# A change to a kernel

A Trainium2 kernel in raw Bass. Each change is traced through the code before it is run; then its result is given, and at the end why.

## The inputs

The reference program's inputs, by name, type and shape:

~~~text
L0_attn_u: float32 [4, 512, 128]
L0_attn_in_proj_w: float32 [560, 128]
L0_attn_conv_w: float32 [128, 1, 4]
L0_attn_conv_b: float32 [128]
L0_attn_out_proj_w: float32 [128, 144]
L0_attn_ln_g: float32 [128]
L0_attn_ln_b: float32 [128]
L0_attn_gn_g: float32 [128]
L0_attn_gn_b: float32 [128]
L0_attn_A_log: float32 [128, 16]
L0_attn_D: float32 [128]
L0_ffn_centroids: float32 [16, 128]
L0_ffn_expert_biases: float32 [16]
L0_ffn_Wr: float32 [16, 128, 128]
L0_ffn_br: float32 [16, 128]
L0_ffn_Ws: float32 [2, 128, 128]
L0_ffn_bs: float32 [2, 128]
~~~

## The kernel

This version passes the check below. Parts that the changes do not touch are left out, as marked.

~~~python
from contextlib import ExitStack
import numpy as np
import concourse.bass as bass
from concourse import mybir
F32 = mybir.dt.float32
BF16 = mybir.dt.bfloat16
ALU = mybir.AluOpType
ACT = mybir.ActivationFunctionType
AX = mybir.AxisListType.X
B, L, D = 4, 512, 128
DS, KW, GN = 16, 4, 8
E = 16
TT = L // 128
NI = D // DS
NG = D // NI
NQ = 4
SP3 = 3
RING = 2 * NQ
DRING = 4
EPS = 1e-5
XP = L + KW - 1
C_ID, C_AVG, C_Y, C_S, C_B, C_G, C_END = np.cumsum([0, 128, 128, NQ * 32, 32, NQ * NI, E]).tolist()
W_DT, W_X, W_Z, W_SBC, W_CEN, W_END = np.cumsum([0] + [D] * 4 + [E]).tolist()
O_RES, O_Y, O_S, O_END = np.cumsum([0] + [D] * 3).tolist()
(V_CW, V_CB, V_LG, V_LB, V_GG, V_GB, V_D, V_BS, V_A, V_EB, V_END) = np.cumsum(
    [0, KW, 1, 1, 1, 1, 1, 1, 2, NG, E]).tolist()
def mamba_moe(nc, x, xT, const, vec, w_in, w_out, w_r, w_s, b_r, out, dt_moved, u_moved):
    with ExitStack() as ctx:
        def sb(name, shape, dt=F32):
            return ctx.enter_context(nc.sbuf_tensor(name, shape, dt))
        def pb(name):
            return ctx.enter_context(nc.psum_tensor(name, [128, L], F32))
        def sem(name):
            return ctx.enter_context(nc.semaphore(name))
        cst = sb("cst", [128, C_END])
        vecs = sb("vecs", [128, V_END])
        win = sb("win", [128, W_END])
        wout = sb("wout", [128, O_END])
        wr = sb("wr", [128, E, D])
        ws = sb("ws", [128, 2, D])
# ... lines 41 to 55 left out
        def v(i, n=1):
            return vecs[:, i:i + n]
        x_tok = sb("x_tok", [128, B * TT, D])
        x_ch = sb("x_ch", [128, B * L])
        xn_ch = sb("xn_ch", [128, B * L])
        h_ch = sb("h_ch", [128, B * L])
# ... lines 62 to 64 left out
        zs = sb("zs", [128, 2 * L])
        sgs = sb("sgs", [128, 2 * L])
        b_row = sb("b_row", [128, 2 * L])
        c_row = sb("c_row", [128, 2 * L])
# ... lines 69 to 86 left out
        sx_t = sb("sx_t", [128, L]); zl = sb("zl", [128, L]); sz_t = sb("sz_t", [128, L]); sg_t = sb("sg_t", [128, L])
        fv = sb("fv", [128, L]); sf_t = sb("sf_t", [128, L]); gf = sb("gf", [128, L])
        yv = sb("yv", [128, L]); sv = sb("sv", [128, L]); yn = sb("yn", [128, L]); yg = sb("yg", [128, L])
        gst = sb("gst", [128, 6]); gmv = sb("gmv", [128, 2]); gm = sb("gm", [128, 2])
        dm = sb("dm", [128, 1]); dm2 = sb("dm2", [128, 1]); gvar = sb("gvar", [128, 1]); gr = sb("gr", [128, 1])
        ga = sb("ga", [128, 1]); gma = sb("gma", [128, 1]); gc = sb("gc", [128, 1])
        o1 = sb("o1", [128, L]); o3 = sb("o3", [128, L])
        da = sb("da", [128, DRING, L])
        dbu = sb("dbu", [128, 2, L])
        hs = sb("hs", [128, RING, L])
        hc = sb("hc", [128, RING, L])
        xg = sb("xg", [128, 2, L])
        da_ps = pb("da_ps")
        u_ps = [pb("u_ps0"), pb("u_ps1")]
        g_ps = [pb("g_ps0")]*2
        f_ps = pb("f_ps")
        y_ps = pb("y_ps")
        s_ps = pb("s_ps")
        work = pb("work")
        work_b = work[:, :].bitcast(BF16)
        def bank(n, first):
            return first if isinstance(n, int) and n == 0 else work
        sxv, szv, sfv, sgv = sx_t[:, :], sz_t[:, :], sf_t[:, :], sg_t[:, :]
        names = """
        cst_in vec_in win_in wout_in wr_in ws_in br_in x0_in x_in xch_in
        set_dve set_act set_pool consts_ready
        ln_stats ln_mv ln1_log ln1_rstd ln1_shift xn_tok_rdy ln2_log ln2_rstd ln2_shift xh_tok_rdy
        pe_xn xn_ch_rdy pe_h h_ch_rdy
        pe_score rt_sc rt_mx rt_scm rt_exp rt_sum rt_rcp rt_pr rt_top rt_top2 rt_rest rt_gate rt_hi rt_res rt_mid rt_lo
        pe_gparts g_parts_rdy br_hi br_mid br_lo br_left
        pe_dt sp_pos sp_abs sp_exp sp_ln dtv_rdy pe_x xpad_rdy cv_a cv_b cv_c cv_rdy sx_e sx_l sx_rdy xc_rdy uv_rdy
        dt_hi dt_res dt_mid dt_lo u_hi u_res u_mid u_lo dt_parts_out u_parts_out dt_parts_rdy u_parts_rdy
        pe_z zl_rdy sz_e sz_l sz_rdy zs_rdy pe_sg sg_e sg_l sgs_rdy bc_rows_rdy b_row_rdy c_row_rdy
        dt_bc da_rdy u_bc dbu_rdy scan_done hc_rdy means_done sums_done
        g_bc xg_rdy ffn_done
        fv_rdy sf_e sf_l sf_rdy gf_rdy yv_rdy sv_rdy gn_stats gn_mv pe_gmu gn_mu gn_dm gn_dm2 pe_gvar gn_var
        gn_log gn_rstd gn_a gn_ma gn_c yn_rdy yg_rdy pe_out o1_rdy o2_rdy o3_rdy out_done
        """.split()
        S = {n: sem(n) for n in names}
        def cols(b):
            return bass.ts(b, L)
        def slot(b):
            return bass.ts(b % 2, L)
        def stepno(b, g):
            return b * NG + (g + 1)
        def ahead(b, g, k):
            return (b, g + k) if g + k < NG else (b + 1, g + k - NG)
        def isfirst(b):
            return isinstance(b, int) and b == 0
        def wait_apart(eng, *pairs):
            pairs = [(name, val if isinstance(val, int) else eng.compute_val(val)) for name, val in pairs]
            eng.wait_ge(S["set_dve"], 1)
            for name, val in pairs:
                eng.wait_ge(S[name], val)
        block = ctx.enter_context(nc.Block())
        @block.sync
        def _(eng):
            eng.dma_start(x_tok[:, 0:TT, :], x[0].rearrange("(t p) d -> p t d", p=128)).then_inc(S["x0_in"], 16)
            eng.dma_start(vecs[:, :], vec).then_inc(S["vec_in"], 16)
            eng.dma_start(cst[:, :], const).then_inc(S["cst_in"], 16)
            eng.dma_start(win[:, :], w_in).then_inc(S["win_in"], 16)
            eng.dma_start(ws[:, :, :], w_s).then_inc(S["ws_in"], 16)
            for b in range(1, B):
                eng.dma_start(x_tok[:, b * TT:(b + 1) * TT, :],
                              x[b].rearrange("(t p) d -> p t d", p=128)).then_inc(S["x_in"], 16)
            eng.dma_start(wr[:, :, :], w_r).then_inc(S["wr_in"], 16)
            eng.dma_start(br[:, :], b_r).then_inc(S["br_in"], 16)
            eng.dma_start(wout[:, :], w_out).then_inc(S["wout_in"], 16)
            eng.dma_start(x_ch[:, :], xT).then_inc(S["xch_in"], 16)
            def parts_out(n, src, moved, out_rdy, parts):
                for s, part in enumerate(parts):
                    wait_apart(eng, (part, n + 1))
                    eng.dma_start(moved[:, 32 * s:32 * s + 32, cols(n)], src[:, s, :]).then_inc(S[out_rdy], 16)
            def parts_in(n, dst, moved, out_rdy, rdy):
                wait_apart(eng, (out_rdy, 16 * SP3 * (n + 1)))
                eng.dma_start(dst[:, :, slot(n)], moved[:, :, cols(n)].rearrange("j r t -> r j t")).then_inc(S[rdy], 16)
            def bc_spread(n):
                wait_apart(eng, ("bc_rows_rdy", n + 1))
                for dst, lo, rdy in ((b_row, 16, "b_row_rdy"), (c_row, 48, "c_row_rdy")):
                    eng.dma_start(dst[:, slot(n)], bc_rows[lo:lo + DS, :].unsqueeze(1).to_broadcast(
                        [DS, NI, L])).then_inc(S[rdy], 16)
            DT = ("dt_hi", "dt_mid", "dt_lo")
            U = ("u_hi", "u_mid", "u_lo")
            def moves(n):
                if isfirst(n):
                    bc_spread(n)
                parts_out(n, dt3, dt_moved, "dt_parts_out", DT)
                if not isfirst(n):
                    bc_spread(n)
                parts_in(n, dt_parts, dt_moved, "dt_parts_out", "dt_parts_rdy")
                parts_out(n, u3, u_moved, "u_parts_out", U)
                parts_in(n, u_parts, u_moved, "u_parts_out", "u_parts_rdy")
            def store(b):
                wait_apart(eng, ("o3_rdy", b + 1))
                eng.dma_start(out[:, cols(b)], o3[:, :]).then_inc(S["out_done"], 16)
            moves(0)
            moves(1)
            with eng.Fori(1, B - 1) as b:
                moves(b + 1)
                store(b - 1)
            store(B - 2)
            store(B - 1)
            eng.wait_ge(S["out_done"], 16 * B)
        @block.vector
        def _(dve):
            def inc(ins, name):
                ins.then_inc(S[name], 1)
            dve.memset(eps_t[:, :], EPS)
            dve.memset(eps2_t[:, :], EPS * EPS)
            dve.memset(one_t[:, :], 1.0)
            dve.memset(top2[:, :, :], -1.0)
            inc(dve.memset(xpad[:, :].rearrange("p (b t) -> p b t", b=B)[:, :, 0:KW - 1], 0.0), "set_dve")
            def ln_stats(k, lo, hi):
                for t in range(lo * TT, hi * TT):
                    last = dve.bn_stats(st1[:, t, :], x_tok[:, t, :])
                inc(last, "ln_stats")
                wait_apart(dve, ("ln_stats", k))
                for t in range(lo * TT, hi * TT):
                    last = dve.bn_aggr(mv1[:, t, :], st1[:, t, :])
                inc(last, "ln_mv")
            def shifts(k, lo, hi):
                tok = slice(lo * TT, hi * TT)
                dve.wait_ge(S["ln_mv"], k)
                for r, nm, rdy, done in ((r1, nm1, "ln1_rstd", "ln1_shift"), (r2, nm2, "ln2_rstd", "ln2_shift")):
                    dve.wait_ge(S[rdy], k)
                    inc(dve.scalar_tensor_tensor(nm[:, tok], mv1[:, tok, 0], -1.0, r[:, tok], ALU.mult, ALU.mult), done)
            def bc_e(t2):
                return t2[:, :].unsqueeze(2).to_broadcast([128, TT, E])
            def rt1(n):
                dve.wait_ge(S["pe_score"], n + 1)
                inc(dve.tensor_tensor(sc[:, :, :], bank(n, s_ps)[:, 0:TT * E].rearrange("p (t e) -> p t e", e=E),
                                      v(V_EB, E).unsqueeze(1).to_broadcast([128, TT, E]), ALU.add), "rt_sc")
            def rt2(n):
                dve.wait_ge(S["rt_sc"], n + 1)
                inc(dve.tensor_reduce(mx[:, :], sc[:, :, :], AX, ALU.max), "rt_mx")
            def rt3(n):
                dve.wait_ge(S["rt_mx"], n + 1)
                inc(dve.tensor_tensor(scm[:, :, :], sc[:, :, :], bc_e(mx), ALU.subtract), "rt_scm")
            def rt4(n):
                dve.wait_ge(S["rt_exp"], n + 1)
                inc(dve.tensor_reduce(sm[:, :], se[:, :, :], AX, ALU.add), "rt_sum")
            def rt5(n):
                dve.wait_ge(S["rt_sum"], n + 1)
                inc(dve.reciprocal(rs[:, :], sm[:, :]), "rt_rcp")
            def rt6(n):
                dve.wait_ge(S["rt_rcp"], n + 1)
                inc(dve.tensor_tensor(pr[:, :, :], se[:, :, :], bc_e(rs), ALU.mult), "rt_pr")
# ... lines 234 to 238 left out
            def rt8(n):
                dve.wait_ge(S["rt_top"], n + 1)
                inc(dve.tensor_copy(top2[:, :, 0:2], top8[:, :, 0:2]), "rt_top2")
# ... lines 242 to 246 left out
            def rt10(n):
                dve.wait_ge(S["rt_rest"], n + 1)
                inc(dve.tensor_tensor(gate[:, :, :], pr[:, :, :], rest[:, :, :], ALU.subtract), "rt_gate")
            def rt11(n):
                dve.wait_ge(S["rt_gate"], n + 1)
                if not isfirst(n):
                    dve.wait_ge(S["pe_gparts"], n)
                inc(dve.tensor_copy(gate3[:, :, 0, :], gate[:, :, :]), "rt_hi")
            def rt12(n):
                dve.wait_ge(S["rt_hi"], n + 1)
                inc(dve.tensor_tensor(gres[:, :, :], gate[:, :, :], gate3[:, :, 0, :], ALU.subtract), "rt_res")
            def rt13(n):
                dve.wait_ge(S["rt_res"], n + 1)
                inc(dve.tensor_copy(gate3[:, :, 1, :], gres[:, :, :]), "rt_mid")
            def rt14(n):
                dve.wait_ge(S["rt_mid"], n + 1)
                inc(dve.tensor_tensor(gate3[:, :, 2, :], gres[:, :, :], gate3[:, :, 1, :], ALU.subtract), "rt_lo")
            def conv(n, k):
                src = xpad[:, bass.ds(n * XP + k, L)]
                dve.wait_ge(S[("cv_a", "cv_b", "cv_c")[k - 1]], n + 1)
                if k == 3 and not isfirst(n):
                    dve.wait_ge(S["xc_rdy"], n)
                a, b = (cv0, cv1) if k % 2 else (cv1, cv0)
                inc(dve.scalar_tensor_tensor(b[:, :], src, v(V_CW + k), a[:, :], ALU.mult, ALU.add),
                    ("cv_b", "cv_c", "cv_rdy")[k - 1])
            def inputs(b, g):
                dve.wait_ge(S["u_bc"], stepno(b, g))
                if g == 0:
                    dve.wait_ge(S["b_row_rdy"], 16 * (b + 1))
                if not (isfirst(b) and g < 2):
                    dve.wait_ge(S["scan_done"], stepno(b, g) - 2)
                inc(dve.tensor_tensor(dbu[:, g % 2, :], u_ps[g % 2][:, :], b_row[:, slot(b)], ALU.mult), "dbu_rdy")
            def scan(b, g):
                dve.wait_ge(S["da_rdy"], stepno(b, g))
                dve.wait_ge(S["dbu_rdy"], stepno(b, g))
                if not (isfirst(b) and g < RING):
                    dve.wait_ge(S["hc_rdy"], stepno(b, g) - RING)
                    dve.wait_ge(S["sums_done"], b * NQ + g // NQ - 1)
                inc(dve.tensor_tensor_scan(hs[:, g % RING, :], da[:, g % DRING, :], dbu[:, g % 2, :], 0.0,
                                           ALU.mult, ALU.add), "scan_done")
            def gated(b, e):
                dve.wait_ge(S["g_bc"], stepno(b, e))
                if not (isfirst(b) and e < 2):
                    dve.wait_ge(S["ffn_done"], stepno(b, e) - 2)
                inc(dve.tensor_tensor(xg[:, e % 2, :], g_ps[e % 2][:, :], xn_ch[:, cols(b)], ALU.mult), "xg_rdy")
            def y_sum(b):
                dve.wait_ge(S["sums_done"], NQ * b + NQ)
                dve.wait_ge(S["xc_rdy"], b + 1)
                if not isfirst(b):
                    dve.wait_ge(S["yn_rdy"], b)
                inc(dve.scalar_tensor_tensor(yv[:, :], xc[:, slot(b)], v(V_D), y_ps[:, :], ALU.mult, ALU.add), "yv_rdy")
            def s_sum(b):
                dve.wait_ge(S["means_done"], NQ * b + NQ)
                dve.wait_ge(S["sgs_rdy"], b + 1)
                if not isfirst(b):
                    dve.wait_ge(S["pe_out"], b)
                inc(dve.tensor_tensor(sv[:, :], s_ps[:, :], sgs[:, slot(b)], ALU.mult), "sv_rdy")
            def gn1(b):
                dve.wait_ge(S["yv_rdy"], b + 1)
                inc(dve.bn_stats(gst[:, :], yv[:, :]), "gn_stats")
            def gn2(b):
                wait_apart(dve, ("gn_stats", b + 1))
                inc(dve.bn_aggr(gmv[:, :], gst[:, :]), "gn_mv")
            def gn3(b):
                dve.wait_ge(S["pe_gmu"], b + 1)
                inc(dve.tensor_copy(gm[:, :], y_ps[:, 0:2]), "gn_mu")
            def gn4(b):
                dve.wait_ge(S["gn_mu"], b + 1)
                inc(dve.tensor_tensor(dm[:, :], gmv[:, 0:1], gm[:, 0:1], ALU.subtract), "gn_dm")
                dve.wait_ge(S["gn_dm"], b + 1)
                inc(dve.tensor_tensor(dm2[:, :], dm[:, :], dm[:, :], ALU.mult), "gn_dm2")
            def gn5(b):
                dve.wait_ge(S["pe_gvar"], b + 1)
                inc(dve.tensor_tensor(gvar[:, :], y_ps[:, 0:1], gm[:, 1:2], ALU.add), "gn_var")
            def gn6(b):
                dve.wait_ge(S["gn_rstd"], b + 1)
                inc(dve.tensor_tensor(ga[:, :], gr[:, :], v(V_GG), ALU.mult), "gn_a")
                dve.wait_ge(S["gn_a"], b + 1)
                inc(dve.tensor_tensor(gma[:, :], gm[:, 0:1], ga[:, :], ALU.mult), "gn_ma")
                dve.wait_ge(S["gn_ma"], b + 1)
                inc(dve.tensor_tensor(gc[:, :], v(V_GB), gma[:, :], ALU.subtract), "gn_c")
            def plus_u(b):
                dve.wait_ge(S["pe_out"], b + 1)
                if not isfirst(b):
                    dve.wait_ge(S["o3_rdy"], b)
                inc(dve.tensor_tensor(o1[:, :], work[:, :], xn_ch[:, cols(b)], ALU.add), "o1_rdy")
            def sequence(b, before, after):
                n = b + 1
                for g in range(NG):
                    if g < NG - 1 or after:
                        inputs(*ahead(b, g, 1))
                    if before:
                        if g == 2:
                            s_sum(b - 1)
                        if g == 3:
                            gn1(b - 1)
                        if g == 4:
                            gn2(b - 1)
                        if g == 5:
                            gn3(b - 1)
                        if g == 6:
                            gn5(b - 1)
                        if g == 7:
                            gn6(b - 1)
                    if after:
                        if g == 5:
                            conv(n, 2)
                        if g == 6:
                            conv(n, 3)
                            rt1(n)
                        if g == 9:
                            rt4(n)
                        if g == 10:
                            rt7(n)
                        if g == 11:
                            rt10(n)
                        if g == 12:
                            rt13(n)
                    scan(b, g)
                    if before:
                        if g == 5:
                            gn4(b - 1)
                    if after:
                        if g == 4:
                            conv(n, 1)
                        if g == 6:
                            rt2(n)
                        if g == 9:
                            rt5(n)
                        if g == 10:
                            rt8(n)
                        if g == 11:
                            rt11(n)
                        if g == 12:
                            rt14(n)
                    gated(b, g)
                    if before:
                        if g == 2:
                            y_sum(b - 1)
                        if g == 11:
                            plus_u(b - 1)
                    if after:
                        if g == 6:
                            rt3(n)
                        if g == 9:
                            rt6(n)
                        if g == 10:
                            rt9(n)
                        if g == 11:
                            rt12(n)
            dve.wait_ge(S["x0_in"], 16)
            ln_stats(1, 0, 1)
            dve.wait_ge(S["vec_in"], 16)
            dve.tensor_tensor(bias_sh[:, :], v(V_BS), v(V_BS + 1), ALU.add).then_inc(S["set_dve"], 1)
            dve.wait_ge(S["cst_in"], 16)
            dve.tensor_copy(sel_ch[:, :, :, :], cst[:, C_B:C_B + NQ * NI].rearrange(
                "p (q i) -> p q i", q=NQ).unsqueeze(2).to_broadcast([128, NQ, DS, NI]))
            dve.tensor_copy(ident_b[:, :], ident).then_inc(S["consts_ready"], 1)
            shifts(1, 0, 1)
            for t in range(TT):
                last = dve.tensor_scalar(xh_tok[:, t, :], x_tok[:, t, :], mv1[:, t, 0:1], r2[:, t:t + 1],
                                         ALU.subtract, ALU.mult)
            inc(last, "xh_tok_rdy")
            dve.wait_ge(S["x_in"], 16 * (B - 1))
            ln_stats(2, 1, B)
# ... lines 412 to 421 left out
            dve.wait_ge(S["ws_in"], 16)
            dve.tensor_tensor(wsum[:, :], ws[:, 0, :], ws[:, 1, :], ALU.add).then_inc(S["set_dve"], 1)
            dve.wait_ge(S["set_dve"], 3)
            dve.scalar_tensor_tensor(wsum[:, :], wsum[:, :], 0.5, ident, ALU.mult, ALU.add).then_inc(
                S["consts_ready"], 1)
            dve.tensor_scalar(bias_sh[:, :], bias_sh[:, :], 0.5, None, ALU.mult).then_inc(S["set_dve"], 1)
            conv(0, 1)
            conv(0, 2)
# ... lines 430 to 441 left out
            dve.wait_ge(S["xc_rdy"], 1)
            inc(dve.tensor_tensor(uv[:, :], dtv[:, :], xc[:, 0:L], ALU.mult), "uv_rdy")
            rt5(0)
            dve.wait_ge(S["uv_rdy"], 1)
# ... lines 446 to 449 left out
            rt7(0)
            dve.wait_ge(S["u_res"], 1)
            inc(dve.tensor_copy(u3[:, 1, :], ur[:, :]), "u_mid")
            rt8(0)
            dve.wait_ge(S["u_mid"], 1)
            inc(dve.tensor_tensor(u3[:, 2, :], ur[:, :], u3[:, 1, :], ALU.subtract), "u_lo")
            for rt in (rt9, rt10, rt11, rt12, rt13, rt14):
                rt(0)
            shifts(2, 1, B)
            inputs(0, 0)
            sequence(0, False, True)
            with dve.Fori(1, B - 1) as b:
                sequence(b, True, True)
            sequence(B - 1, True, False)
            b = B - 1
            for piece in (s_sum, y_sum, gn1, gn2, gn3, gn4, gn5, gn6, plus_u):
                piece(b)
        @block.scalar
        def _(act):
            def go(name, dst, src, func, **kw):
                act.activation(dst, src, func, **kw).then_inc(S[name], 1)
            def sigmoid(part, n, names, t, src):
                if part == 0:
                    go(names[0], t, src, ACT.Exp, scale=-1.0)
                elif part == 1:
                    act.wait_ge(S[names[0]], n + 1)
                    go(names[1], t, t, ACT.Ln, bias=one_t[:, :])
                else:
                    act.wait_ge(S[names[1]], n + 1)
                    go(names[2], src, t, ACT.Exp, scale=-1.0)
            def rstd(n, need, mid, done, var, t):
                act.wait_ge(S[need], n + 1)
                go(mid, t, var, ACT.Ln, bias=eps_t[:, :])
                act.wait_ge(S[mid], n + 1)
                go(done, t, t, ACT.Exp, scale=-0.5)
# ... lines 485 to 490 left out
            def ln1(n):
                act.wait_ge(S["ln1_shift"], 1 if isfirst(n) else 2)
                if not isfirst(n):
                    act.wait_ge(S["pe_xn"], n)
                normed(xn_tok, n, r1, nm1, "xn_tok_rdy")
            def ln2(n):
                act.wait_ge(S["ln2_shift"], 1 if isfirst(n) else 2)
                if not isfirst(n):
                    act.wait_ge(S["pe_h"], n)
                normed(xh_tok, n, r2, nm2, "xh_tok_rdy")
            def xn_out(n):
                act.wait_ge(S["pe_xn"], n + 1)
                act.activation(xn_now[:, :], work[:, :], ACT.Copy)
                go("xn_ch_rdy", xn_ch[:, cols(n)], work[:, :], ACT.Copy)
            def h_out(n):
                act.wait_ge(S["pe_h"], n + 1)
                go("h_ch_rdy", h_ch[:, cols(n)], bank(n, g_ps[0])[:, :], ACT.Identity, scale=v(V_LG), bias=v(V_LB))
# ... lines 508 to 513 left out
            def sp_2(n):
                act.wait_ge(S["sp_abs"], n + 1)
                go("sp_exp", sp[:, :], sp[:, :], ACT.Exp, scale=-1.0)
            def sp_3(n):
                act.wait_ge(S["sp_exp"], n + 1)
                go("sp_ln", sp[:, :], sp[:, :], ACT.Ln, bias=one_t[:, :])
# ... lines 520 to 528 left out
            def f_out(b):
                act.wait_ge(S["ffn_done"], stepno(b, E - 1))
                act.wait_ge(S["set_dve"], 4)
                if not isfirst(b):
                    act.wait_ge(S["gf_rdy"], b)
                go("fv_rdy", fv[:, :], f_ps[:, :], ACT.Identity, bias=bias_sh[:, :])
            SX = ("sx_e", "sx_l", "sx_rdy")
# ... lines 536 to 541 left out
            def zl_out(n):
                act.wait_ge(S["pe_z"], n + 1)
                if not isfirst(n):
                    act.wait_ge(S["zs_rdy"], n)
                go("zl_rdy", zl[:, :], work[:, :], ACT.Copy)
            def szp(part, n):
# ... lines 548 to 554 left out
            def sfp(part, b):
                if part == 0:
                    act.wait_ge(S["fv_rdy"], b + 1)
                    if not isfirst(b):
                        act.wait_ge(S["gf_rdy"], b)
                sigmoid(part, b, ("sf_e", "sf_l", "sf_rdy"), sfv, fv[:, :] if part == 0 else sfv)
            def bc_out(n):
# ... lines 562 to 571 left out
            def part_mid(n, need, done, src, dst):
                act.wait_ge(S[need], n + 1)
                go(done, dst[:, 1, :], src[:, :], ACT.Copy)
            def rt_exp(n):
                act.wait_ge(S["rt_scm"], n + 1)
                go("rt_exp", se[:, :, :], scm[:, :, :], ACT.Exp)
            def g_parts_out(n):
                act.wait_ge(S["pe_gparts"], n + 1)
                go("g_parts_rdy", g_parts[:, slot(n)], work_b[0:SP3 * E, 0:L], ACT.Copy)
            def decay(b, g):
                act.wait_ge(S["dt_bc"], stepno(b, g))
                if not (isfirst(b) and g < DRING):
                    act.wait_ge(S["scan_done"], stepno(b, g) - DRING)
                go("da_rdy", da[:, g % DRING, :], da_ps[:, :], ACT.Exp, scale=a_neg[:, g:g + 1])
            def gn_apply(b):
                act.wait_ge(S["gn_c"], b + 1)
                act.wait_ge(S["yv_rdy"], b + 1)
                if not isfirst(b):
                    act.wait_ge(S["yg_rdy"], b)
                go("yn_rdy", yn[:, :], yv[:, :], ACT.Identity, scale=ga[:, :], bias=gc[:, :])
            def hi_dt(n):
                part_hi(n, "dtv_rdy", "dt_hi", dtv, dt3, "dt_parts_out")
            def hi_u(n):
                part_hi(n, "uv_rdy", "u_hi", uv, u3, "u_parts_out")
            def mid_dt(n):
                part_mid(n, "dt_res", "dt_mid", dtr, dt3)
            def mid_u(n):
                part_mid(n, "u_res", "u_mid", ur, u3)
# ... lines 600 to 608 left out
            def sequence(b, before, after):
                n = b + 1
                for g in range(NG):
                    if g < NG - 2 or after:
                        decay(*ahead(b, g, 2))
                    if after and g == 0:
                        ln1(n)
                    if before:
                        if g == 0:
                            f_out(b - 1)
                        if g == 2:
                            sfp(0, b - 1)
                            sfp(1, b - 1)
                            sfp(2, b - 1)
                        if g == 6:
                            rstd(b - 1, "gn_var", "gn_log", "gn_rstd", gvar[:, :], gr[:, :])
                        if g == 7:
                            gn_apply(b - 1)
                    if g == 5:
                        szp(0, b)
                        szp(1, b)
                        szp(2, b)
                    if after:
                        if g == 1:
                            ln2(n)
                            xn_out(n)
                        if g == 2:
                            h_out(n)
                        if g == 3:
                            x_out(n)
                            conv_0(n)
                        if g == 4:
                            sp_1(n)
                            sp_2(n)
                            sp_3(n)
                        if g == 6:
                            hi_dt(n)
                            sx(0, n)
                            sx(1, n)
                            sx(2, n)
                        if g == 7:
                            rt_exp(n)
                            bc_out(n)
                            sgp(0, n)
                            mid_dt(n)
                        if g == 8:
                            hi_u(n)
                        if g == 9:
                            mid_u(n)
                        if g == 10:
                            sgp(1, n)
                            sgp(2, n)
                        if g == 12:
                            zl_out(n)
                        if g == 13:
                            g_parts_out(n)
# ... lines 665 to 687 left out
            sgp(1, 0)
            zl_out(0)
            g_parts_out(0)
            act.wait_ge(S["set_act"], 2)
            decay(0, 0)
            decay(0, 1)
            sgp(2, 0)
            sequence(0, False, True)
            with act.Fori(1, B - 1) as b:
                sequence(b, True, True)
            sequence(B - 1, True, False)
            f_out(B - 1)
            for part in range(3):
                sfp(part, B - 1)
            rstd(B - 1, "gn_var", "gn_log", "gn_rstd", gvar[:, :], gr[:, :])
            gn_apply(B - 1)
        @block.gpsimd
        def _(pool):
            def tt(name, dst, a, b, op):
                pool.tensor_tensor(dst, a, b, op).then_inc(S[name], 1)
            def outputs(b, g):
                waits = [("scan_done", stepno(b, g))]
                if g == 0:
                    waits.append(("c_row_rdy", 16 * (b + 1)))
                if not (isfirst(b) and g < RING):
                    waits.append(("sums_done", b * NQ + g // NQ - 1))
                wait_apart(pool, *waits)
                tt("hc_rdy", hc[:, g % RING, :], hs[:, g % RING, :], c_row[:, slot(b)], ALU.mult)
            def softplus(n):
                wait_apart(pool, ("sp_pos", n + 1), ("sp_ln", n + 1),
                           *([] if isfirst(n) else [("u_lo", n)]))
                tt("dtv_rdy", dtv[:, :], spp[:, :], sp[:, :], ALU.add)
            def dt_split(n, k):
                pool.wait_ge(S[("dt_hi", "dt_mid")[k]], n + 1)
                if k == 0:
                    tt("dt_res", dtr[:, :], dtv[:, :], dt3[:, 0, :], ALU.subtract)
                else:
                    tt("dt_lo", dt3[:, 2, :], dtr[:, :], dt3[:, 1, :], ALU.subtract)
            def u_split(n, k):
                pool.wait_ge(S[("u_hi", "u_mid")[k]], n + 1)
                if k == 0:
                    tt("u_res", ur[:, :], uv[:, :], u3[:, 0, :], ALU.subtract)
                else:
                    tt("u_lo", u3[:, 2, :], ur[:, :], u3[:, 1, :], ALU.subtract)
            def x_silu(n):
                wait_apart(pool, ("sx_rdy", n + 1), ("cv_rdy", n + 1))
                tt("xc_rdy", xc[:, slot(n)], cv1[:, :], sxv, ALU.mult)
            def x_dt(n):
                wait_apart(pool, ("xc_rdy", n + 1), ("dtv_rdy", n + 1))
                tt("uv_rdy", uv[:, :], dtv[:, :], xc[:, slot(n)], ALU.mult)
            def z_silu(n):
                wait_apart(pool, ("sz_rdy", n + 1))
                tt("zs_rdy", zs[:, slot(n)], zl[:, :], szv, ALU.mult)
            def f_silu(b):
                pool.wait_ge(S["sf_rdy"], b + 1)
                if not isfirst(b):
                    pool.wait_ge(S["o2_rdy"], b)
                tt("gf_rdy", gf[:, :], fv[:, :], sfv, ALU.mult)
            def y_gate(b):
                wait_apart(pool, ("yn_rdy", b + 1), ("zs_rdy", b + 1),
                           *([] if isfirst(b) else [("pe_out", b)]))
                tt("yg_rdy", yg[:, :], yn[:, :], zs[:, slot(b)], ALU.mult)
            def times_g(b):
                pool.wait_ge(S["o1_rdy"], b + 1)
                pool.wait_ge(S["gf_rdy"], b + 1)
                tt("o2_rdy", o1[:, :], o1[:, :], gf[:, :], ALU.mult)
            def plus_x(b):
                wait_apart(pool, ("o2_rdy", b + 1), ("xch_in", 16),
                           *([] if isfirst(b) else [("out_done", 16 * b)]))
                tt("o3_rdy", o3[:, :], o1[:, :], x_ch[:, cols(b)], ALU.add)
            def sequence(b, before, after):
                n = b + 1
                for g in range(NG):
                    outputs(b, g)
                    if before:
                        if g == 3:
                            f_silu(b - 1)
                        if g == 7:
                            y_gate(b - 1)
                        if g == 12:
                            times_g(b - 1)
                        if g == 14:
                            plus_x(b - 1)
                    if g == 5:
                        z_silu(b)
                    if after:
                        if g == 4:
                            softplus(n)
                        if g == 6:
                            dt_split(n, 0)
                            x_silu(n)
                        if g == 7:
                            dt_split(n, 1)
                            x_dt(n)
                        if g == 8:
                            u_split(n, 0)
                        if g == 9:
                            u_split(n, 1)
            dt_split(0, 0)
            dt_split(0, 1)
            sequence(0, False, True)
            with pool.Fori(1, B - 1) as b:
                sequence(b, True, True)
            sequence(B - 1, True, False)
            f_silu(B - 1)
            y_gate(B - 1)
            times_g(B - 1)
            plus_x(B - 1)
        @block.tensor
        def _(pe):
            def flip(n, src, rdy, after, done, first=work):
                pe.wait_ge(S[rdy], n + 1)
                after()
                for t in range(TT):
                    mm = pe.transpose(bank(n, first)[:, t * 128:(t + 1) * 128], src[:, t, :], ident)
                mm.then_inc(S[done], 1)
            def project(n, w, after, done, first=work):
                after()
                pe.matmul(bank(n, first)[:, :], win[:, w:w + D], h_ch[:, cols(n)], start=True, stop=True).then_inc(S[done], 1)
            def last(name, count):
                def wait():
                    pe.wait_ge(S[name], count)
                return wait
            def nothing():
                pass
            def scores(n, after):
                after()
                for t in range(TT):
                    mm = pe.matmul(bank(n, s_ps)[:, t * E:(t + 1) * E], xn_now[:, t * 128:(t + 1) * 128],
                                   win[:, W_CEN:W_CEN + E], start=True, stop=True)
                mm.then_inc(S["pe_score"], 1)
            def gate_parts(n, after):
# ... lines 820 to 824 left out
                mm.then_inc(S["pe_gparts"], 1)
            def spread(b, g, ps, parts, now):
                q, j = divmod(g, NQ)
                if isfirst(b) and g < NQ:
# ... lines 829 to 834 left out
            def spread_dt(b, g):
# ... lines 836 to 843 left out
                if not (isfirst(b) and g < 1):
                    pe.wait_ge(S["da_rdy"], stepno(b, g) - 1)
                spread(b, g, da_ps[:, :], dt_parts, dt3).then_inc(S["dt_bc"], 1)
            def spread_u(b, g):
                if isfirst(b):
# ... lines 849 to 855 left out
                if not (isfirst(b) and g < 2):
                    pe.wait_ge(S["dbu_rdy"], stepno(b, g) - 2)
                spread(b, g, u_ps[g % 2][:, :], u_parts, u3).then_inc(S["u_bc"], 1)
            def spread_gate(b, e):
                wait_apart(pe, *([("g_parts_rdy", b + 1)] if e == 0 else []),
                           *([] if isfirst(b) and e < 1 else [("xg_rdy", stepno(b, e) - 1)]))
                pe.matmul(g_ps[e % 2][:, :], sel_ex[:, e, :], g_parts[:, slot(b)], start=True, stop=True).then_inc(S["g_bc"], 1)
            def expert(b, e):
                pe.wait_ge(S["xg_rdy"], stepno(b, e))
                mm = pe.matmul(f_ps[:, :], wr[:, e, :], xg[:, e % 2, :], start=False, stop=(e == E - 1))
                mm.then_inc(S["ffn_done"], 1)
            def shared_tokens(b):
                if not isfirst(b):
                    pe.wait_ge(S["fv_rdy"], b)
                pe.matmul(f_ps[:, :], wsum[:, :], xn_ch[:, cols(b)], start=True, stop=False)
            def gated_biases(b):
                if isfirst(b):
                    pe.wait_ge(S["br_lo"], 1)
                for k in range(SP3):
                    pe.matmul(f_ps[:, :], br_parts[:, k, :], g_parts[:, slot(b)], start=False, stop=False)
            def state_mean(b, q):
                pe.wait_ge(S["scan_done"], b * NG + NQ * (q + 1))
                if q == 0 and not isfirst(b):
                    pe.wait_ge(S["sv_rdy"], b)
                for j in range(NQ):
                    tile = slice(32 * j, 32 * j + 32)
                    mm = pe.matmul(s_ps[tile, :], sel_s, hs[:, (NQ * q + j) % RING, :],
                                   start=(q == 0), stop=(q == NQ - 1))
                mm.then_inc(S["means_done"], 1)
            def state_sum(b, q):
                pe.wait_ge(S["hc_rdy"], b * NG + NQ * (q + 1))
                if q == 0 and not isfirst(b):
                    pe.wait_ge(S["gn_var"], b)
                for j in range(NQ):
                    tile = slice(32 * j, 32 * j + 32)
                    mm = pe.matmul(y_ps[tile, :], sel_y[:, q, :], hc[:, (NQ * q + j) % RING, :],
                                   start=(q == 0), stop=(q == NQ - 1))
                mm.then_inc(S["sums_done"], 1)
            def gn_mean(b):
                pe.wait_ge(S["gn_mv"], b + 1)
                pe.matmul(y_ps[:, 0:2], g_avg, gmv[:, :], start=True, stop=True).then_inc(S["pe_gmu"], 1)
            def gn_spread(b):
                pe.wait_ge(S["gn_mu"], b + 1)
                pe.wait_ge(S["gn_dm2"], b + 1)
                pe.matmul(y_ps[:, 0:1], g_avg, dm2[:, :], start=True, stop=True).then_inc(S["pe_gvar"], 1)
            def out_res(b, after):
                after()
                if isfirst(b):
                    pe.wait_ge(S["wout_in"], 16)
                pe.matmul(work[:, :], wout[:, O_RES:O_RES + D], h_ch[:, cols(b)], start=True, stop=False)
            def out_s(b):
                pe.wait_ge(S["sv_rdy"], b + 1)
                pe.matmul(work[:, :], wout[:, O_S:O_S + D], sv[:, :], start=False, stop=False)
            def out_y(b):
                pe.wait_ge(S["yg_rdy"], b + 1)
                pe.matmul(work[:, :], wout[:, O_Y:O_Y + D], yg[:, :], start=False, stop=True).then_inc(S["pe_out"], 1)
            def sequence(b, before, after):
                n = b + 1
                for g in range(NG):
                    if g < NG - 2 or after:
                        spread_u(*ahead(b, g, 2))
                    if g < NG - 2 or after:
                        spread_dt(*ahead(b, g, 2))
                    if before and g == 0:
                        expert(b - 1, E - 1)
                    if g == 1:
                        if before:
                            state_sum(b - 1, NQ - 1)
                        if not isfirst(b):
                            shared_tokens(b)
                    if g == 2:
                        gated_biases(b)
                    if g >= 1:
                        expert(b, g - 1)
                    if before and g == 0:
                        state_mean(b - 1, NQ - 1)
                    if g in (5, 8, 13):
                        state_mean(b, (5, 8, 13).index(g))
                    if g in (7, 11, 14):
                        state_sum(b, (7, 11, 14).index(g))
                    if after and g == 1:
                        flip(n, xn_tok, "xn_tok_rdy", last("zl_rdy", 1) if isfirst(b) else last("g_parts_rdy", n), "pe_xn")
                    if after and g == 2:
                        flip(n, xh_tok, "xh_tok_rdy", last("xn_ch_rdy", n + 1), "pe_h")
                    if after and g == 3:
                        project(n, W_X, last("h_ch_rdy", n + 1), "pe_x")
                    if before and g == 4:
                        gn_mean(b - 1)
                    if after and g == 4:
                        project(n, W_DT, last("xpad_rdy", n + 1), "pe_dt")
                    if before and g == 5:
                        gn_spread(b - 1)
                    if after and g == 5:
                        scores(n, last("sp_abs", n + 1))
                    if after and g == 6:
                        project(n, W_SBC, last("rt_sc", n + 1), "pe_sg")
                    if before and g == 8:
                        out_res(b - 1, last("sg_e", n + 1) if after else last("g_parts_rdy", b + 1))
                    if before and g == 9:
                        out_s(b - 1)
                    if before and g == 10:
                        out_y(b - 1)
                    if after and g == 12:
                        project(n, W_Z, last("o1_rdy", b) if before else last("sg_e", n + 1), "pe_z")
                    if after and g == 13:
                        gate_parts(n, last("zl_rdy", n + 1))
                    if g < NG - 1 or after:
                        spread_gate(*ahead(b, g, 1))
            pe.wait_ge(S["cst_in"], 16)
            flip(0, xn_tok, "xn_tok_rdy", nothing, "pe_xn")
            flip(0, xh_tok, "xh_tok_rdy", nothing, "pe_h", g_ps[0])
            pe.wait_ge(S["win_in"], 16)
            project(0, W_X, last("h_ch_rdy", 1), "pe_x", u_ps[0])
            project(0, W_DT, nothing, "pe_dt", da_ps)
            scores(0, last("xn_ch_rdy", 1))
            project(0, W_SBC, nothing, "pe_sg", y_ps)
            pe.wait_ge(S["consts_ready"], 3)
            pe.wait_ge(S["wr_in"], 16)
            shared_tokens(0)
            project(0, W_Z, last("xn_ch_rdy", 1), "pe_z")
            spread_dt(0, 0)
            spread_u(0, 0)
            gate_parts(0, last("zl_rdy", 1))
            spread_dt(0, 1)
            spread_gate(0, 0)
            spread_u(0, 1)
            sequence(0, False, True)
            with pe.Fori(1, B - 1) as b:
                sequence(b, True, True)
            sequence(B - 1, True, False)
            expert(B - 1, E - 1)
            state_mean(B - 1, NQ - 1)
            out_res(B - 1, last("o1_rdy", B - 1))
            state_sum(B - 1, NQ - 1)
            out_s(B - 1)
            gn_mean(B - 1)
            gn_spread(B - 1)
            out_y(B - 1)
def kernel(**inputs):
    import concourse.bacc as bacc
    from concourse.bass_utils import run_bass_kernel_spmd
    a = {k: np.asarray(val) for k, val in inputs.items()}
    x = np.ascontiguousarray(a["L0_attn_u"])
    def f(v):
        return np.asarray(v, np.float32)
    p = np.arange(128)
    const = np.zeros((128, C_END), np.float32)
    const[:, C_ID:C_ID + 128] = np.eye(128)
    const[:, C_AVG:C_AVG + 128] = (p[:, None] // DS == p[None, :] // DS) / (D // GN)
    for q in range(NQ):
        const[p, C_Y + 32 * q + NI * q + p % NI] = 1.0
        for s in range(NQ):
            for i in range(NI):
                const[32 * s + NI * q + i, C_B + NI * q + i] = 1.0
    const[p, C_S + p // NI] = 1.0 / D
    for s in range(SP3):
        const[E * s + np.arange(E), C_G + np.arange(E)] = 1.0
    w = a["L0_attn_in_proj_w"].T
    parts = {name: w[:, lo:hi] for name, lo, hi in (
        ("x", 0, D), ("z", D, 2 * D), ("dt", 2 * D, 3 * D), ("res", 3 * D, 4 * D),
        ("b", 4 * D, 4 * D + DS), ("c", 4 * D + DS, 4 * D + 2 * DS), ("sg", 4 * D + 2 * DS, 4 * D + 3 * DS))}
    sg_tiles = np.zeros((D, NQ, 32), np.float32)
    sg_tiles[:, :, 0:DS] = parts["sg"][:, None, :]
    sg_tiles[:, 0, DS:] = parts["b"]
    sg_tiles[:, 1, DS:] = parts["c"]
    w_in = np.concatenate([parts["dt"], parts["x"], parts["z"], sg_tiles.reshape(D, D), a["L0_ffn_centroids"].T], 1)
    wo = a["L0_attn_out_proj_w"].T
    wos = np.zeros((NQ, 32, D), np.float32)
    wos[:, 0:DS, :] = wo[None, D:D + DS, :]
    w_out = np.concatenate([parts["res"], wo[0:D], wos.reshape(D, D)], 1)
    a_rows = a["L0_attn_A_log"].reshape(NQ, NQ, NI, DS).transpose(3, 2, 1, 0).reshape(128, NG)
    vec = np.concatenate([
        a["L0_attn_conv_w"][:, 0, :], *[a["L0_attn_" + k][:, None] for k in
                                        ("conv_b", "ln_g", "ln_b", "gn_g", "gn_b", "D")],
        a["L0_ffn_bs"].T, a_rows, np.broadcast_to(a["L0_ffn_expert_biases"], (128, E))], 1)
    arrays = {
        "x": x, "xT": x.reshape(B * L, D).T, "const": const, "vec": vec, "w_in": w_in, "w_out": w_out,
        "w_r": a["L0_ffn_Wr"].transpose(2, 0, 1), "w_s": a["L0_ffn_Ws"].transpose(2, 0, 1), "b_r": np.tile(a["L0_ffn_br"], (SP3, 1)),
    }
    arrays = {k: np.ascontiguousarray(val) for k, val in arrays.items()}
    nc = bacc.Bacc("TRN2", target_bir_lowering=False, num_devices=1)
    args = [nc.dram_tensor(f"in_{k}", val.shape, mybir.dt.from_np(val.dtype), kind="ExternalInput").ap()
            for k, val in arrays.items()]
    args.append(nc.dram_tensor("out_ch", (D, B * L), F32, kind="ExternalOutput").ap())
    args += [nc.dram_tensor(name, (NQ, SP3 * 32, B * L), BF16, kind="Internal").ap() for name in ("dt_moved", "u_moved")]
    mamba_moe(nc, *args)
    r = run_bass_kernel_spmd(nc, [{f"in_{k}": val for k, val in arrays.items()}], core_ids=[0])
    return np.ascontiguousarray(r.results[0]["out_ch"].T.reshape(B, L, D))
~~~

## The check

Each version is built for the chip and then run in the instruction-level simulator with its race detector on. The run must end, and the outputs must be finite and agree with the reference within bounds. A version can fail by a data race, a semaphore race, a deadlock, NaN or inf, wrong values, a read of memory that it has not written, or a refusal by the build. The simulator fills memory that was never written with NaN and refuses most reads of bytes that still belong to an earlier tile.

## Change 1, to the kernel above

~~~diff
--- before.py
+++ after.py
@@ -16,6 +16,7 @@
 NQ = 4
 SP3 = 3
 RING = 2 * NQ
+HALVES = (slice(0, L // 2), slice(L // 2, L))
 DRING = 4
 EPS = 1e-5
 XP = L + KW - 1
@@ -120,7 +121,7 @@
         dt_bc da_rdy u_bc dbu_rdy scan_done hc_rdy means_done sums_done
         g_bc xg_rdy ffn_done
         fv_rdy sf_e sf_l sf_rdy gf_rdy yv_rdy sv_rdy gn_stats gn_mv pe_gmu gn_mu gn_dm gn_dm2 pe_gvar gn_var
-        gn_log gn_rstd gn_a gn_ma gn_c yn_rdy yg_rdy pe_out o1_rdy o2_rdy o3_rdy out_done
+        gn_log gn_rstd gn_a gn_ma gn_c yn_rdy yg_rdy pe_out o1_rdy o2_rdy gfx_rdy rest_rdy o3_rdy out_done
         """.split()
         S = {n: sem(n) for n in names}
         def cols(b):
@@ -185,8 +186,10 @@
                 moves(b + 1)
                 store(b - 1)
             store(B - 2)
-            store(B - 1)
-            eng.wait_ge(S["out_done"], 16 * B)
+            for k, half in enumerate(HALVES):
+                eng.wait_ge(S["o3_rdy"], B + k)
+                eng.dma_start(out[:, (B - 1) * L:][:, half], o3[:, half]).then_inc(S["out_done"], 16)
+            eng.wait_ge(S["out_done"], 16 * (B + 1))
         @block.vector
         def _(dve):
             def inc(ins, name):
@@ -284,6 +287,10 @@
                     dve.wait_ge(S["sums_done"], b * NQ + g // NQ - 1)
                 inc(dve.tensor_tensor_scan(hs[:, g % RING, :], da[:, g % DRING, :], dbu[:, g % 2, :], 0.0,
                                            ALU.mult, ALU.add), "scan_done")
+            def last_output():
+                b, g = B - 1, NG - 1
+                dve.wait_ge(S["scan_done"], stepno(b, g))
+                inc(dve.tensor_tensor(hc[:, g % RING, :], hs[:, g % RING, :], c_row[:, slot(b)], ALU.mult), "hc_rdy")
             def gated(b, e):
                 dve.wait_ge(S["g_bc"], stepno(b, e))
                 if not (isfirst(b) and e < 2):
@@ -350,7 +357,7 @@
                             gn6(b - 1)
                     if after:
                         if g == 5:
-                            conv(n, 2)
+                            conv(n, 1)
                         if g == 6:
                             conv(n, 3)
                             rt1(n)
@@ -367,8 +374,6 @@
                         if g == 5:
                             gn4(b - 1)
                     if after:
-                        if g == 4:
-                            conv(n, 1)
                         if g == 6:
                             rt2(n)
                         if g == 9:
@@ -379,6 +384,8 @@
                             rt11(n)
                         if g == 12:
                             rt14(n)
+                    if not after and g == NG - 1:
+                        last_output()
                     gated(b, g)
                     if before:
                         if g == 2:
@@ -386,6 +393,8 @@
                         if g == 11:
                             plus_u(b - 1)
                     if after:
+                        if g == 5:
+                            conv(n, 2)
                         if g == 6:
                             rt3(n)
                         if g == 9:
@@ -462,8 +471,20 @@
                 sequence(b, True, True)
             sequence(B - 1, True, False)
             b = B - 1
-            for piece in (s_sum, y_sum, gn1, gn2, gn3, gn4, gn5, gn6, plus_u):
+            for piece in (y_sum, gn1, gn2, s_sum, gn3, gn4, gn5, gn6):
                 piece(b)
+            dve.wait_ge(S["gn_c"], b + 1)
+            inc(dve.tensor_scalar(yn[:, :], yv[:, :], ga[:, :], gc[:, :], ALU.mult, ALU.add), "yn_rdy")
+            dve.wait_ge(S["yn_rdy"], b + 1)
+            dve.wait_ge(S["zs_rdy"], b + 1)
+            inc(dve.tensor_tensor(yg[:, :], yn[:, :], zs[:, slot(b)], ALU.mult), "yg_rdy")
+            dve.wait_ge(S["gf_rdy"], b + 1)
+            for k, half in enumerate(HALVES):
+                dve.wait_ge(S["pe_out"], b + 1 + k)
+                inc(dve.tensor_tensor(o3[:, half], work[:, half], gf[:, half], ALU.mult), "o2_rdy")
+                dve.wait_ge(S["o2_rdy"], b + 1 + k)
+                dve.wait_ge(S["rest_rdy"], 1)
+                inc(dve.tensor_tensor(o3[:, half], o3[:, half], o1[:, half], ALU.add), "o3_rdy")
         @block.scalar
         def _(act):
             def go(name, dst, src, func, **kw):
@@ -700,7 +721,6 @@
             for part in range(3):
                 sfp(part, B - 1)
             rstd(B - 1, "gn_var", "gn_log", "gn_rstd", gvar[:, :], gr[:, :])
-            gn_apply(B - 1)
         @block.gpsimd
         def _(pool):
             def tt(name, dst, a, b, op):
@@ -758,7 +778,8 @@
             def sequence(b, before, after):
                 n = b + 1
                 for g in range(NG):
-                    outputs(b, g)
+                    if g < NG - 1 or after:
+                        outputs(b, g)
                     if before:
                         if g == 3:
                             f_silu(b - 1)
@@ -790,9 +811,12 @@
                 sequence(b, True, True)
             sequence(B - 1, True, False)
             f_silu(B - 1)
-            y_gate(B - 1)
-            times_g(B - 1)
-            plus_x(B - 1)
+            b = B - 1
+            pool.wait_ge(S["gf_rdy"], b + 1)
+            pool.wait_ge(S["o3_rdy"], b)
+            tt("gfx_rdy", o1[:, :], xn_ch[:, cols(b)], gf[:, :], ALU.mult)
+            pool.wait_ge(S["gfx_rdy"], 1)
+            tt("rest_rdy", o1[:, :], o1[:, :], x_ch[:, cols(b)], ALU.add)
         @block.tensor
         def _(pe):
             def flip(n, src, rdy, after, done, first=work):
@@ -983,14 +1007,17 @@
             with pe.Fori(1, B - 1) as b:
                 sequence(b, True, True)
             sequence(B - 1, True, False)
+            state_sum(B - 1, NQ - 1)
             expert(B - 1, E - 1)
             state_mean(B - 1, NQ - 1)
             out_res(B - 1, last("o1_rdy", B - 1))
-            state_sum(B - 1, NQ - 1)
+            gn_mean(B - 1)
             out_s(B - 1)
-            gn_mean(B - 1)
             gn_spread(B - 1)
-            out_y(B - 1)
+            pe.wait_ge(S["yg_rdy"], B)
+            for half in HALVES:
+                pe.matmul(work[:, half], wout[:, O_Y:O_Y + D], yg[:, half], start=False, stop=True).then_inc(
+                    S["pe_out"], 1)
 def kernel(**inputs):
     import concourse.bacc as bacc
     from concourse.bass_utils import run_bass_kernel_spmd
~~~

### Trace

1. Hunks in order.
 - `HALVES` is added: columns 0:256 and 256:512.
 - Semaphores `gfx_rdy` and `rest_rdy` are added.
 - Sync: the last store becomes two half DMAs on `o3_rdy` 4 and 5, with a final wait of `out_done` 80.
 - DVE gains `last_output`, which writes `hc` slot 7 and increments `hc_rdy`.
 - `conv(n,1)` moves to g=5 before the scan, and `conv(n,2)` to g=5 after `gated`.
 - `last_output` is called in the last batch between `scan(3,15)` and `gated(3,15)`.
 - DVE tail: pieces reordered; `yn`, `yg` and `o3` are now written there, with reads of `work`, `gf`, `o1`.
 - ACT: the final `gn_apply` is removed.
 - Pool: `outputs(3,15)` is skipped; the tail writes `o1` twice, with `gfx_rdy` and `rest_rdy`.
 - PE tail: `state_sum` moves earlier, `gn_mean` goes before `out_s`, and `out_y` becomes two half matmuls with two `pe_out` increments.

2. Constants: NI=8, NG=16, RING=8, B=4. For b=3, `stepno(3,g)`=49+g. Final counts: `out_done` gets 3+2 DMAs, so 80 agrees. `pe_out` reaches 5, `o3_rdy` 5, `o2_rdy` 5, `hc_rdy` 63 from Pool plus 1 from DVE, so 64. No total falls short.

3. Convolution move. `conv(n,1)` waits `cv_a` n+1, `conv(n,2)` waits `cv_b`, and `conv(n,3)` at g=6 waits `cv_c`. Each reads what the previous one signalled, in the same order. `cv_a` comes from ACT's `conv_0` at g=3, whose lines are left out, but its consumer only moved later. At g=5 DVE still reaches `scan(b,5)` after ACT can deliver the value. PE's flow for `pe_x` at g=3 needs nothing from DVE beyond earlier steps. This closes.

4. `last_output` operands: `hs[:,7,:]` after `scan_done` 64, `c_row[:, slot(3)]`, and destination `hc[:,7,:]`, all fp32 in SBUF. Does DVE know that the `c_row` DMA landed? It has no `c_row_rdy` wait, but Pool waits for 64 before `outputs(3,0)`, and `scan(3,15)` waits `hc_rdy` 56, which is past that. Is slot 7 free? Its last reader is `state_sum(3,1)`, and `scan(3,15)` waits `sums_done` 3*4+3-1=14, which that sum signals. Both memory questions close.

5. Is the `hc_rdy` increment ordered against Pool's increments? Waits before `last_output` on DVE: `da_rdy` 64, `dbu_rdy` 64, `hc_rdy` 56, `sums_done` 14, `scan_done` 64. Together they prove Pool only up to `outputs(3,7)`, count 56. Pool's steps 8 to 14 (counts 57 to 63) may be outstanding. The earlier DVE waits (`g_bc`, `u_bc`, `pe_out` for `plus_u(2)`) bring no later Pool step.

6. Is any `hc_rdy` wait below 64 still open then? `state_sum(3,2)` waits 3*16+12=60. PE issues it at g=14. What must PE have done for DVE to reach `last_output`? `spread_u(3,15)` and `spread_dt(3,15)` are issued at PE g=13. `gated(3,14)` needs `spread_gate(3,14)`, also g=13. `gated(3,15)` needs the one after `state_sum(3,2)`, but `last_output` stands before `gated(3,15)`. So DVE can increment while PE sits at the wait for 60.

7. By hand: Pool has finished g=8, 9 and 10, count 59, and is late on g=11 (it also has `times_g(2)` and its step 12 ahead). DVE adds one, giving 60. PE passes and reads `hc` slot 3, holding `outputs(3,11)`, before Pool writes it. The wait for 60 can be met by Pool's 60th product or by DVE's. Before the change one in-order Pool producer made every intermediate count unambiguous. This is a semaphore race with no closing line.

8. The last wait for 64 needs both producers' full set, so `state_sum(3,3)` itself is sound.

9. Other semaphores with a changed incrementer. `yn_rdy`: `y_sum(3)` waits 3 before DVE makes 4. `yg_rdy`: PE used 3 for `out_y(2)`, and DVE's `plus_u(2)` waited `pe_out` 3. `o2_rdy`: `f_silu(3)` waits 3, then `gf_rdy` 4 gates DVE. `o3_rdy`: Pool waits 3 before `rest_rdy`, and DVE waits `rest_rdy` before its increment. These four are ordered.

10. Overwriting `o3`. `store(2)` reads `o3[:, :]` after `o3_rdy` 3. The removed `plus_x(3)` carried `("out_done", 48)`. The new DVE write `o3[:, half] = work*gf` waits `gf_rdy`, `pe_out` 4 and nothing on `out_done`; Pool's new tail waits only `o3_rdy`. The completion semaphore is what orders a DMA, so the write is unordered with the store's read. The DMA probably ends well earlier in time, but no line says so: a data race.

11. Half matmuls. DVE reads `work[:, 0:256]` at `pe_out` 4 while PE may write `work[:, 256:512]`, the same 2 KiB bank on the same partitions. The Trainium skill's PSUM page says a TensorE write and a VectorE access to one bank × quadrant collide even at disjoint columns. DVE waits 5 only before the second half. This is a bank conflict, also open. Accumulation itself is fine: `out_res` starts the group over the full bank.

12. Pool tail: `o1` is rewritten after `plus_x(2)` read it, proved by `o3_rdy` 3; the second op waits `gfx_rdy`. The DVE read of `o1` waits `rest_rdy`. `xn_ch`, `gf` and `x_ch` are written earlier. Legal and ordered.

13. PE tail: `gn_mean(3)` waits `gn_mv`, after `y_sum` has read `y_ps`; `out_s` waits `sv_rdy`, given by `s_sum` after `gn2`, which does not need `out_s`. `state_mean(3,3)` precedes and feeds `s_sum`. No cycle is found.

14. Weighing. Three faults stand: the `hc_rdy` semaphore shared by unordered producers (batch 3, steps 14 and 15), then the `o3` overwrite without an `out_done` wait, then the shared `work` bank. The first is met earliest in the run, while the two data faults lie in the tail. The forecast is a semaphore race, with a data race as the close alternative.

Verdict before the run: it fails with a semaphore race (chance of passing: 4 in 100).

### Result

The version failed with a semaphore race.

~~~text
SemaphoreRace: DVE (I-1133) increments semaphore 197:hc_rdy from 63 to 64 and is not ordered after PE (I-2948)'s wait for it >= 60, which can be met by Pool (I-2081) (incremented it to 57), Pool (I-2085) (incremented it to 58), Pool (I-2089) (incremented it to 59), Pool (I-2093) (incremented it to 60) and also by Pool (I-2081) (incremented it to 57), Pool (I-2085) (incremented it to 58), Pool (I-2089) (incremented it to 59) and this update: on hardware the wait may pass after either.
~~~

## Trying a fix

Steps 5 to 7 found it: `last_output` raises `hc_rdy` 63 to 64 unordered with Pool's increments 57 to 60, which PE's wait for 60 needs. DVE must wait for 63. Steps 10 and 11 hold too: `o3` needs `out_done` 48, and `work` reads need `pe_out` 5.

~~~diff
--- before.py
+++ after.py
@@ -291,4 +291,5 @@
                 b, g = B - 1, NG - 1
                 dve.wait_ge(S["scan_done"], stepno(b, g))
+                dve.wait_ge(S["hc_rdy"], stepno(b, g) - 1)
                 inc(dve.tensor_tensor(hc[:, g % RING, :], hs[:, g % RING, :], c_row[:, slot(b)], ALU.mult), "hc_rdy")
             def gated(b, e):
@@ -480,6 +481,7 @@
             inc(dve.tensor_tensor(yg[:, :], yn[:, :], zs[:, slot(b)], ALU.mult), "yg_rdy")
             dve.wait_ge(S["gf_rdy"], b + 1)
+            dve.wait_ge(S["out_done"], 16 * b)
             for k, half in enumerate(HALVES):
-                dve.wait_ge(S["pe_out"], b + 1 + k)
+                dve.wait_ge(S["pe_out"], b + len(HALVES))
                 inc(dve.tensor_tensor(o3[:, half], work[:, half], gf[:, half], ALU.mult), "o2_rdy")
                 dve.wait_ge(S["o2_rdy"], b + 1 + k)
~~~

The wait for 63 puts DVE's increment after every Pool product that PE's wait for 60 counts. Pool reaches `outputs(3,14)` on `scan_done` 63 and `sums_done` 14, neither needing `last_output`, so no cycle forms. `out_done` 48 comes from three stores issued before the halves, and both half matmuls precede `pe_out` 5. The remaining risk is a hidden fault in the reordered tail or in left-out lines; a pass is likely. Chance of passing: 87 in 100.

The patched version stopped with an error in the simulator.

~~~text
RuntimeError: I-2982: start=False matmul into work outside an open accumulation group in that PSUM bank (none started, already stopped, or the data belongs to another group): missing start=True?
~~~

### A second try, on top of the first

The semaphore race is gone; the first try's patch left a fault that it had hidden. The message refuses a `start=False` matmul into `work`. `out_res(B - 1)` opens the group over all 512 columns and `out_s` keeps it open; then the change writes `work[:, half]` twice, both with `stop=True`. The second half certainly follows a stop in the same bank. Whether a half-width member itself may be refused is not settled here. Moving the stop alone might not do. One full-width `out_y(B - 1)` satisfies both readings, and DVE must anyway wait for the whole bank before reading it. `pe_out` then ends at 4, so the DVE wait becomes `b + 1`; the half-width `o3` work and stores stay.

~~~diff
--- before.py
+++ after.py
@@ -483,5 +483,5 @@
             dve.wait_ge(S["out_done"], 16 * b)
             for k, half in enumerate(HALVES):
-                dve.wait_ge(S["pe_out"], b + len(HALVES))
+                dve.wait_ge(S["pe_out"], b + 1)
                 inc(dve.tensor_tensor(o3[:, half], work[:, half], gf[:, half], ALU.mult), "o2_rdy")
                 dve.wait_ge(S["o2_rdy"], b + 1 + k)
@@ -1017,8 +1017,5 @@
             out_s(B - 1)
             gn_spread(B - 1)
-            pe.wait_ge(S["yg_rdy"], B)
-            for half in HALVES:
-                pe.matmul(work[:, half], wout[:, O_Y:O_Y + D], yg[:, half], start=False, stop=True).then_inc(
-                    S["pe_out"], 1)
+            out_y(B - 1)
 def kernel(**inputs):
     import concourse.bacc as bacc
~~~

`out_res`, `out_s` and `out_y` now form the same full-width group as in the passing kernel, with one start and one stop. `out_y(3)` waits `yg_rdy` 4, which DVE supplies before waiting `pe_out` 4, so no cycle forms and no count is short. DVE reads `work` only after its last writer. What remains is a fault hidden later in the `o3` arithmetic or the two half stores; their waits and final `out_done` 80 agree. Chance of passing: 92 in 100.

The patched version passed the check.

The run confirms that the patched version passes the check; it was not run on a chip. The faults are cured, not hidden. It gives up the two half matmuls and DVE's read of the first half beside PE's second. DVE's wait for 63 is more order than a semaphore of its own would need. No run tested the `out_done` wait alone.

## Why change 1 failed

The rule comes from the first message: a wait must not be satisfiable by alternative increments that nothing orders. Before the change Pool, in order, was the one producer of `hc_rdy`.

A chip could be harmed: the engines are independent by the Trainium skill's overview page, so PE could read `hc` slot 3 before `outputs(3,11)` has written it and sum stale values (not run).

The second fault has its own rule in the simulator: in this kernel a `start=False` matmul needs an open group in its PSUM bank on its partitions, so within a group here only the last matmul there may carry `stop=True`. The single `out_y` had kept it. The two stops account for a refusal of the second half only. The first half follows no stop in its group, and of the causes that the message lists "already stopped" fits the second half. By the Trainium skill's PSUM page the last-matmul flag has no observable effect on hardware, so this refusal alone shows no wrong sum on a chip.

The trace in hindsight. The forecast was right. Steps 5 to 7 decided it. Step 10 is loose where it says that Pool's new tail waits only `o3_rdy`: the tail also waits `gf_rdy` and `gfx_rdy`, and none of the three orders the store's read. The first result settles the `hc_rdy` doubt only. The hazards of steps 10 and 11 hold in the printed code, but no run reported either; the patched version has neither. Step 11's "Accumulation itself is fine" did not survive: the run of the first try refused a `start=False` matmul into `work`. The step looked only at the start of the group, and not at the two stops. Step 3 leaned on `conv_0`, which is left out, for the `cv_a` signal.

To carry over. When one product of a series moves to another engine but keeps the series' semaphore, check every lower wait on that semaphore: if the new engine's increment is ordered neither after that wait nor after the increments that it counts, it can stand in for a missing one. The patch takes the second way. When one matmul of a group is split within a bank, check its stop as well as its start.
